# A change to a kernel

A Trainium2 kernel in raw Bass. Each change is traced through the code before it is run; then its result is given, and at the end why.

## The inputs

The reference program's inputs, by name, type and shape:

~~~text
x: float32 [128, 128, 384]
adj: bool [128, 128, 128]
L0_gnn_W: float32 [12, 384, 32]
L0_gnn_b: float32 [32]
L0_gnn_w_src: float32 [12, 32, 1]
L0_gnn_w_dst: float32 [12, 32, 1]
L0_gnn_H_w: float32 [384, 384]
L0_gnn_H_b: float32 [384]
L1_gnn_Wq: float32 [384, 384]
L1_gnn_bq: float32 [384]
L1_gnn_Wk: float32 [384, 384]
L1_gnn_bk: float32 [384]
L1_gnn_Wv: float32 [384, 384]
L1_gnn_bv: float32 [384]
L1_gnn_Wf: float32 [384, 384]
L1_gnn_bf: float32 [384]
~~~

## The kernel

This version passes the check below. Parts that the changes do not touch are left out, as marked.

~~~python
from contextlib import ExitStack
import concourse.bass as bass
from concourse import mybir
ALU = mybir.AluOpType
ACT = mybir.ActivationFunctionType
AX_X = mybir.AxisListType.X
F32 = mybir.dt.float32
BF16 = mybir.dt.bfloat16
F16 = mybir.dt.float16
I32 = mybir.dt.int32
RMAX = bass.bass_isa.ReduceOp.max
U8 = mybir.dt.uint8
P = 128
UNROLL = 4
EPS = 1e-5
MASKED0 = -999.0
NEG = -9e15
SLOPE = 0.2
PS = 1024.0
HS = 1024.0
W_TOP, V_TOP = 2.0 ** 13, 2.0 ** 5
W_H, W_G, W_Q, W_K, W_V, W_F, V0, V1, M_GB = range(9)
def program(nc, x, adj, W, b, w_src, w_dst, HwT, H_b, Wq, bq, Wk, bk, Wv, bv, Wf, bf, out):
    NB, N, D = x.shape
    E = b.shape[0]
    A = D // E
    HEADS = 6
    DH = D // HEADS
    KC = D // P
    HP = P // DH
    AB = 512 // N
    assert N == P and KC == 3 and A == 12 and E == 32 and HP == 2 and NB % UNROLL == 0
    SCALE = float(DH) ** -0.5
    with ExitStack() as ctx:
# ... lines 35 to 38 left out
        ident = sb("ident", [P, P])
        identb = sb("identb", [P, P], BF16)
# ... lines 41 to 46 left out
        fac = sb("fac", [P, 8])
        qkb = sb("qkb", [P, 2, KC])
        bvr = sb("bvr", [P, D])
        bfr = sb("bfr", [P, D])
        b0r = sb("b0r", [P, E])
        w_ds = sb("w_ds", [P, 2, D])
        sel_d = sb("sel_d", [96, A, P], BF16)
        one_s = sb("one_s", [96, A, P], BF16)
        sel_b = sb("sel_b", [96, P], BF16)
        hb = sb("hb", [96, D])
        hbp = sb("hbp", [96, D], BF16)
        hbr = sb("hbr", [96, D])
        hbm = sb("hbm", [96, D], BF16)
        mhalf = sb("mhalf", [P, 1])
        xin = sb("xin", [P, 4, D])
        adj8 = sb("adj8", [P, 4, N], U8)
        maskb = sb("maskb", [P, 4, N], BF16)
        h0 = sb("h0", [P, 4, D])
        xh = sb("xh", [P, 2, D])
        tg = sb("tg", [P, 2, D])
# ... lines 67 to 69 left out
        h0T = sb("h0T", [P, 2, 2, KC, N], F16)
        th = sb("th", [P, 2, D])
        ths = sb("ths", [P, 2, D])
        hs = sb("hs", [P, 2, A, E])
        hp32 = sb("hp32", [P, 2, A, E])
        hp = sb("hp", [P, 2, 2, A, E + 1], F16)
        sd32 = sb("sd32", [P, 2 * A])
        sdn = sb("sdn", [P, 2, 3, 32], BF16)
        sdp = sb("sdp", [96, 2, N], BF16)
        u2 = sb("u2", [P, 2, A, N])
        lk = sb("lk", [P, 2, A, N])
        p0 = sb("p0", [P, 2, A, N])
        p0T = sb("p0T", [P, 2, 2, A, N], F16)
        mx0 = sb("mx0", [P, 2, A])
        rd0 = sb("rd0", [P, 2, A])
# ... lines 85 to 88 left out
        x1 = sb("x1", [P, 2, D])
        x1b = sb("x1b", [P, 2, D])
        h1 = sb("h1", [P, 2, D])
        h1T = sb("h1T", [P, 2, 2, KC, N], F16)
        qkT = sb("qkT", [P, 2, 2, KC, N])
        vs = sb("vs", [P, 2, D])
        vp32 = sb("vp32", [P, 2, D])
        vp = sb("vp", [P, 2, 2, HEADS, DH + 1], F16)
        p1 = sb("p1", [P, 2, HP, KC, N])
        p1T = sb("p1T", [P, 2, 2, HP, KC, N], F16)
# ... lines 99 to 101 left out
        cx = sb("cx", [P, 2, D])
        cxT = sb("cxT", [P, 2, 2, KC, N], F16)
        outs = sb("outs", [P, 2, D])
        res = sb("res", [P, 2, D])
        bst = [sb(f"bst{i}", [P, 2, 6]) for i in range(2)]
        mv = [sb(f"mv{i}", [P, 2, 2]) for i in range(2)]
        ve = [sb(f"ve{i}", [P, 2, 1]) for i in range(2)]
        rstd = [sb(f"rstd{i}", [P, 2, 1]) for i in range(2)]
        nmr = [sb(f"nmr{i}", [P, 2, 1]) for i in range(2)]
# ... lines 111 to 125 stand in the diff
        setup_pool = sem("setup_pool")
        setup_dve = sem("setup_dve")
        maxima_done = sem("maxima_done")
        maxima_spread = sem("maxima_spread")
        scales_done = sem("scales_done")
        weights_done = sem("weights_done")
        x_loaded = [sem(f"x_loaded{i}") for i in range(4)]
        adj_loaded = [sem(f"adj_loaded{i}") for i in range(4)]
        stored = [sem(f"stored{i}") for i in range(2)]
        names = """bn0_done aggr0_done ve0_done rstd0_done nmr0_done h0_done xh_done mask_done
            h0T_mm h0T_done H_mm th_done hp_done gate_mm tg_done ths_done sd32_done sdhi_done sdr1_done
            sdmid_done sdlo_done sdT_mm sd_done h0Th_done h1Th_done cxTh_done z_mm u2a_done u2_done lka_done lk_done mx0a_done mx0_done p0a_done p0_done
            p0Ta_mm p0T_mm p0Tah_done p0Th_done p0Ta_done p0T_done p1Th_done hph_done hpl_done vh_done vl_done pv0_mm rd0_done feat_done fpos_done fexp_done elu_done eg_done x1_done sg_done hq_done hg_done c0_done
            bn1_done aggr1_done ve1_done rstd1_done nmr1_done h1_done x1b_done h1T_mm h1T_done qk_mm qk_done
            v_mm v_done sc_mm mx1_done mxn_done p1_done p1T_mm p1T_done pv1_mm rd1_done cx_done cxT_mm cxT_done
            out_mm hs_done vs_done outs_done res_done""".split()
        s = {n: sem(n) for n in names}
        def after(eng, name, g):
            if not isinstance(g, int) or 0 <= g < NB:
                eng.wait_ge(s[name], g + 1)
        def steps(eng, body):
# ... lines 147 to 150 left out
            with eng.Fori(2, NB // UNROLL - 1) as turn:
                for j in range(UNROLL):
                    body(turn * UNROLL + j, j, turn, lambda k: True)
# ... lines 154 to 157 left out
        def _(sp):
            def load(g, slot):
                sp.dma_start(xin[:, slot, :], x[g]).then_inc(x_loaded[slot], 16)
                sp.dma_start(adj8[:, slot, :], adj[g]).then_inc(adj_loaded[slot], 16)
            def on_rows(v, rows):
                return v.rearrange("(o n) -> o n", o=1).to_broadcast([rows, v.shape[0]])
            load(0, 0)
            for n, (dst, src) in enumerate([
# ... lines 166 to 170 left out
            def body(t, j, turn, live):
                if live(-2):
                    after(sp, "xh_done", t - 2)
                    after(sp, "mask_done", t - 2)
# ... lines 175 to 178 left out
            steps(sp, lambda t, j, turn, live: None if isinstance(t, int) and t < 0 else body(t, j, turn, live))
# ... lines 180 to 182 left out
        def _(pool):
            for n, m in enumerate((ident, identb, sel_d, one_s, sel_b)):
                nc.gpsimd.memset(m[:], 0.0).then_inc(setup_pool, 1)
            nc.gpsimd.memset(mhalf[:], -0.5).then_inc(setup_pool, 1)
            for m in (hp, vp):
# ... lines 188 to 191 left out
            for m in (ident, identb):
# ... lines 193 to 195 left out
            for r in range(3):
                for m, first in ((sel_d, 0), (one_s, A)):
                    nc.gpsimd.affine_select(out=m[:], in_=m[:], compare_op=ALU.not_equal, fill=1.0,
                                            base=-(32 * r + first), pattern=[[-1, A], [0, P]],
# ... lines 200 to 202 left out
                nc.gpsimd.affine_select(out=sel_b[:], in_=sel_b[:], compare_op=ALU.not_equal, fill=1.0,
                                        base=-32 * r, pattern=[[0, P]], channel_multiplier=1).then_inc(setup_pool, 1)
                count += 1
                pool.wait_ge(setup_pool, count)
            nc.gpsimd.memset(sdn[:], 0.0).then_inc(setup_pool, 1)
            pool.wait_ge(maxima_done, 1)
            nc.gpsimd.partition_all_reduce(wall[:], wmax[:], P, RMAX).then_inc(maxima_spread, 1)
            for n in (9, 10, 13):
# ... lines 211 to 216 stand in the diff
                    after(pool, "h0_done", t)
                    nc.gpsimd.tensor_tensor(xh[:, j % 2, :], xin[:, j, :], h0[:, j, :], ALU.add).then_inc(s["xh_done"], 1)
                if live(1):
                    g, i, k = t - 1, (j - 1) % 2, (j - 1) % 4
                    nc.gpsimd.tensor_scalar(sg[:, i, :], tg[:, i, :], 1.0, 0.5, ALU.add, ALU.mult).then_inc(s["sg_done"], 1)
                    nc.gpsimd.tensor_scalar(hq[:, i, :], h0[:, k, :], 1.0, 1.0, ALU.add, ALU.mult).then_inc(s["hq_done"], 1)
                    after(pool, "sg_done", g)
                    after(pool, "hq_done", g)
                    nc.gpsimd.tensor_tensor(hq[:, i, :], hq[:, i, :], sg[:, i, :], ALU.mult).then_inc(s["hg_done"], 1)
                    after(pool, "hg_done", g)
# ... lines 227 to 253 stand in the diff
                if live(0):
# ... lines 255 to 268 stand in the diff
                    if not isinstance(t, int) or t - 3 >= 2:
# ... lines 270 to 275 stand in the diff
            act.wait_ge(scales_done, 1)
            act.wait_ge(weights_done, 1)
            def body(t, j, turn, live):
                a, b_, c, d = t, t - 1, t - 2, t - 3
                i0, i1 = j % 2, (j + 1) % 2
# ... lines 281 to 297 stand in the diff
                    nc.scalar.activation(th[:, i0, :], ps[:, B_H, 0:D], ACT.Tanh,
                                         scale=inv[:, W_H:W_H + 1]).then_inc(s["th_done"], 1)
# ... lines 300 to 335 stand in the diff
                    after(act, "xh_done", t - 3)
# ... lines 337 to 356 stand in the diff
                    for h in range(HEADS):
                        n, m = h % 2, h // 2
# ... lines 359 to 367 stand in the diff
            count = 0
            def chain(instruction):
                nonlocal count
                count += 1
                instruction.then_inc(setup_dve, 1)
                dve.wait_ge(setup_dve, count)
            ts, tt, stt = nc.vector.tensor_scalar, nc.vector.tensor_tensor, nc.vector.scalar_tensor_tensor
            chain(nc.vector.memset(wmax[:], 0.0))
            for n, (col, src) in enumerate([(m, w32(m).rearrange("p c n -> p (c n)")) for m in range(6)]
                                           + [(M_GB, hb[:]), (V0, b0r[:]), (V1, bvr[:])]):
                dve.wait_ge(w_loaded[n], 16)
                last = nc.vector.tensor_reduce(wmax[0:src.shape[0], col:col + 1], src, AX_X, ALU.max,
                                               apply_absolute_value=True)
            last.then_inc(maxima_done, 1)
            dve.wait_ge(maxima_spread, 1)
            for dst, src in ((V0, W_H), (V1, W_V), (W_G, M_GB), (W_Q, W_K)):
# ... lines 384 to 388 left out
            chain(ts(scl[:, 0:6], scl[:, 0:6], W_TOP, None, ALU.mult))
            chain(ts(scl[:, 6:8], scl[:, 6:8], V_TOP, None, ALU.mult))
            chain(ts(inv[:, 0:6], wall[:, 0:6], 1.0 / (W_TOP * HS), None, ALU.mult))
            chain(ts(inv[:, 6:8], wall[:, 6:8], 1.0 / V_TOP, None, ALU.mult))
            for dst, f, other in ((W_H, inv, scl[:, V0:V0 + 1]), (W_V, inv, scl[:, V1:V1 + 1])):
                chain(tt(fac[:, dst:dst + 1], f[:, dst:dst + 1], other, ALU.mult))
            chain(stt(fac[:, W_F:W_F + 1], inv[:, W_F:W_F + 1], HS, inv[:, V1:V1 + 1], ALU.mult, ALU.mult))
            chain(ts(fac[:, W_G:W_G + 1], inv[:, W_G:W_G + 1], 0.5, None, ALU.mult))
            chain(ts(b0r[:], b0r[:], scl[:, V0:V0 + 1], None, ALU.mult))
            chain(ts(bvr[:], bvr[:], scl[:, V1:V1 + 1], None, ALU.mult))
# ... lines 399 to 401 left out
            chain(ts(hb[:], hb[:], scl[0:96, W_G:W_G + 1], HS, ALU.mult, ALU.mult))
            nc.vector.tensor_copy(hbp[:], hb[:]).then_inc(scales_done, 1)
            dve.wait_ge(scales_done, 1)
            chain(tt(hbr[:], hb[:], hbp[:], ALU.subtract))
            chain(nc.vector.tensor_copy(hbm[64:96], hbr[64:96]))
            chain(nc.vector.tensor_copy(hbp[32:64], hbr[32:64]))
            chain(tt(hbp[64:96], hbr[64:96], hbm[64:96], ALU.subtract))
            for m in range(6):
                chain(ts(whi[:, m], w32(m), scl[:, m:m + 1], None, ALU.mult))
                last = stt(wlo[:, m], w32(m), scl[:, m:m + 1], whi[:, m], ALU.mult, ALU.subtract)
            last.then_inc(weights_done, 1)
            def norm(k, src, g, i, between):
                nc.vector.bn_stats(bst[k][:, i, :], src).then_inc(s[f"bn{k}_done"], 1)
                after(dve, f"bn{k}_done", g)
                between()
                nc.vector.bn_aggr(mv[k][:, i, :], bst[k][:, i, :]).then_inc(s[f"aggr{k}_done"], 1)
                after(dve, f"aggr{k}_done", g)
                nc.vector.tensor_scalar(ve[k][:, i, :], mv[k][:, i, 1:2], EPS, None, ALU.add).then_inc(s[f"ve{k}_done"], 1)
            def norm_bias(k, g, i):
                after(dve, f"rstd{k}_done", g)
                nc.vector.scalar_tensor_tensor(nmr[k][:, i, :], mv[k][:, i, 0:1], -1.0, rstd[k][:, i, :],
                                               ALU.mult, ALU.mult).then_inc(s[f"nmr{k}_done"], 1)
            def low_part(name, low, source, scale, high, g):
                after(dve, f"{name}h_done", g)
                nc.vector.scalar_tensor_tensor(low, source, scale, high, ALU.mult,
                                               ALU.subtract).then_inc(s[f"{name}_done"], 1)
            pv1 = ps[:, B_PV1, 0:HEADS * (DH + 1)].rearrange("p (h e) -> p h e", e=DH + 1)
            def body(t, j, turn, live):
                a, b_, c, d = t, t - 1, t - 2, t - 3
                i0, i1 = j % 2, (j + 1) % 2
                if live(2):
                    pv = ps[:, B_PV0, 0:A * (E + 1)].rearrange("p (a e) -> p a e", e=E + 1)
                    after(dve, "pv0_mm", c)
                    nc.vector.reciprocal(rd0[:, i0, :], pv[:, :, E:E + 1]).then_inc(s["rd0_done"], 1)
                    after(dve, "rd0_done", c)
                    nc.vector.scalar_tensor_tensor(feat[:, i0, :].rearrange("p (a e) -> p a e", e=E), pv[:, :, 0:E],
                                                   inv[:, V0:V0 + 1], rd0[:, i0, :].unsqueeze(2).to_broadcast([P, A, E]),
                                                   ALU.mult, ALU.mult).then_inc(s["feat_done"], 1)
                    after(dve, "feat_done", c)
                    nc.vector.tensor_scalar(fpos[:, i0, :], feat[:, i0, :], 0.0, None, ALU.max).then_inc(s["fpos_done"], 1)
                if live(0):
                    low_part("h0T", h0T[:, i0, 1], bank(B_H0T), HS, h0T[:, i0, 0], a)
                if live(2):
                    after(dve, "fpos_done", c)
                    after(dve, "fexp_done", c)
                    nc.vector.scalar_tensor_tensor(eg[:, i0, :], fexp[:, i0, :], 1.0, fpos[:, i0, :], ALU.min,
                                                   ALU.add).then_inc(s["elu_done"], 1)
                    after(dve, "elu_done", c)
                    after(dve, "c0_done", c)
                    nc.vector.tensor_tensor(eg[:, i0, :], eg[:, i0, :], sg[:, i0, :], ALU.mult).then_inc(s["eg_done"], 1)
                    after(dve, "eg_done", c)
# ... lines 453 to 537 stand in the diff
            mm = nc.tensor.matmul
            pe.wait_ge(setup_pool, 21)
            pe.wait_ge(weights_done, 1)
            def transposes(dst, src):
                for c in range(KC):
                    last = nc.tensor.transpose(dst[:, c, :], src[:, c * P:(c + 1) * P], ident[:])
                return last
            def values_of(dst, pT, v):
                mm(dst, pT[:, 0, :], v[:, 0, :], start=True, stop=False)
                mm(dst, pT[:, 0, :], v[:, 1, :], start=False, stop=False)
                return mm(dst, pT[:, 1, :], v[:, 0, :], start=False, stop=True)
            def project(dst, name, xT, w, g, start=True):
                after(pe, f"{name}h_done", g)
                for c in range(KC):
                    for n, part in enumerate((whi, wlo)):
                        mm(dst, xT[:, 0, c, :], part[:, w, c, :], start=(start and c == 0 and n == 0), stop=False)
                after(pe, f"{name}_done", g)
                for c in range(KC):
                    last = mm(dst, xT[:, 1, c, :], whi[:, w, c, :], start=False, stop=(c == KC - 1))
                return last
# ... lines 558 to 592 stand in the diff
                            terms = [(part, x, k) for part, x in ((whi, 0), (wlo, 0), (whi, 1)) for k in range(KC)]
                            for n_, (part, x, k) in enumerate(terms):
                                last = mm(ps[:, B_QK + n, m * N:(m + 1) * N], part[:, w, k, m * P:(m + 1) * P],
# ... lines 596 to 618 stand in the diff
                        mm(bank(B_SC + n), identb[:], mk, start=True, stop=False)
                    for h in range(HEADS):
                        q = slice(DH * (h % 2), DH * (h % 2) + DH)
# ... lines 622 to 642 stand in the diff
                        last = values_of(ps[:, B_PV0, h * (E + 1):(h + 1) * (E + 1)],
                                         p0T[:, i1, :, h, :], hp[:, i1, :, h, :])
# ... lines 645 to 652 stand in the diff
           L1_gnn_Wk, L1_gnn_bk, L1_gnn_Wv, L1_gnn_bv, L1_gnn_Wf, L1_gnn_bf):
    import numpy as np
    import concourse.bacc as bacc
    from concourse import mybir as mb
    from concourse.bass_utils import run_bass_kernel_spmd
# ... lines 658 to 673 left out
    for name, v in arrays.items():
# ... lines 675 to 678 left out
    r = run_bass_kernel_spmd(nc, [{f"in_{k}": v for k, v in arrays.items()}], core_ids=[0])
    return r.results[0]["out_x"]
~~~

## The check

Each version is built for the chip and then run in the instruction-level simulator with its race detector on. The run must end, and the outputs must be finite and agree with the reference within bounds. A version can fail by a data race, a semaphore race, a deadlock, NaN or inf, wrong values, a read of memory that it has not written, or a refusal by the build. The simulator fills memory that was never written with NaN and refuses most reads of bytes that still belong to an earlier tile.

## Change 1, to the kernel above

~~~diff
--- before.py
+++ after.py
@@ -111,15 +111,15 @@
         ps = ctx.enter_context(nc.psum_tensor("ps", [P, 8, 512], F32))
         def bank(i, n=N, k=KC):
             return ps[:, i, 0:k * n].rearrange("p (c n) -> p c n", n=n)
-        B_H0T, B_GATE, B_H, B_SD, B_CTXT, B_OUT, B_PV1, B_PV0, B_H1T, B_V = 4, 4, 6, 3, 4, 0, 5, 5, 3, 7
-        B_P1T, B_QK, B_P0T, B_SC = 0, 1, 4, 0
+        B_H0T, B_GATE, B_H, B_SD, B_CTXT, B_OUT, B_PV1, B_PV0, B_H1T, B_V = 4, 4, 6, 2, 1, 5, 0, 5, 4, 6
+        B_P1T, B_QK, B_P0T, B_SC = 0, 0, (5, 6, 4), 0
         Z_BANKS = (2, 3, 7)
         def w32(m):
             return (u2, p0, lk)[m // 2][:, m % 2, 0:KC * D // N, :].rearrange("p a n -> p (a n)").rearrange(
                 "p (c n) -> p c n", n=D)
         p1T_banks = ps[:, B_P1T:B_P1T + 2, 0:KC * N].rearrange("p b (c n) -> p b c n", n=N)
-        p0T_banks = {"a": ps[:, B_P0T:B_P0T + 2, :].rearrange("p b (c n) -> p (b c) n", n=N),
-                     "": bank(B_P0T + 2, k=AB)}
+        p0T_banks = {"a": ps[:, B_P0T[0]:B_P0T[0] + 2, :].rearrange("p b (c n) -> p (b c) n", n=N),
+                     "": bank(B_P0T[2], k=AB)}
         heads_of = {"a": slice(0, 2 * AB), "": slice(2 * AB, A)}
         sdT_bank = ps[0:96, B_SD, 0:N // 2].bitcast(BF16)
         w_loaded = [sem(f"w_loaded{i}") for i in range(14)]
@@ -211,6 +211,27 @@
                 pool.wait_ge(w_loaded[n], 16)
             pool.wait_ge(scales_done, 1)
             def body(t, j, turn, live):
+                if live(0):
+                    after(pool, "th_done", t)
+                    after(pool, "sd32_done", t - 1)
+                    nc.gpsimd.tensor_tensor(ths[:], th[:, j % 2, :].unsqueeze(1).to_broadcast([P, 2, D]), w_ds[:],
+                                            ALU.mult).then_inc(s["ths_done"], 1)
+                if live(2):
+                    g, i = t - 2, (j - 2) % 2
+                    after(pool, "ve1_done", g)
+                    nc.gpsimd.tensor_tensor(rstd[1][:, i, :], ve[1][:, i, :], mhalf[:], ALU.pow).then_inc(s["rstd1_done"], 1)
+                if live(0):
+                    after(pool, "hs_done", t)
+                    nc.gpsimd.tensor_tensor(hp32[:, j % 2], hs[:, j % 2], b0r[:].unsqueeze(1).to_broadcast([P, A, E]),
+                                            ALU.add).then_inc(s["hp_done"], 1)
+                if live(-1):
+                    g, i, k = t + 1, (j + 1) % 2, (j + 1) % 4
+                    pool.wait_ge(adj_loaded[k], 16 * (turn + (1 if j == 3 else 0)) + 16)
+                    after(pool, "sc_mm", g - 4)
+                    after(pool, "ve0_done", g)
+                    nc.gpsimd.tensor_tensor(rstd[0][:, i, :], ve[0][:, i, :], mhalf[:], ALU.pow).then_inc(s["rstd0_done"], 1)
+                    nc.gpsimd.tensor_scalar(maskb[:, k, :], adj8[:, k, :], -1.0, -NEG, ALU.add,
+                                            ALU.mult).then_inc(s["mask_done"], 1)
                 if live(1):
                     after(pool, "tg_done", t - 1)
                 if live(0):
@@ -227,27 +248,6 @@
                     nc.gpsimd.tensor_tensor(c0[:, i, :], xh[:, i, :], hq[:, i, :], ALU.subtract).then_inc(s["c0_done"], 1)
                 if live(2):
                     g, i = t - 2, (j - 2) % 2
-                    after(pool, "ve1_done", g)
-                    nc.gpsimd.tensor_tensor(rstd[1][:, i, :], ve[1][:, i, :], mhalf[:], ALU.pow).then_inc(s["rstd1_done"], 1)
-                if live(0):
-                    after(pool, "th_done", t)
-                    after(pool, "sd32_done", t - 1)
-                    nc.gpsimd.tensor_tensor(ths[:], th[:, j % 2, :].unsqueeze(1).to_broadcast([P, 2, D]), w_ds[:],
-                                            ALU.mult).then_inc(s["ths_done"], 1)
-                if live(0):
-                    after(pool, "hs_done", t)
-                    nc.gpsimd.tensor_tensor(hp32[:, j % 2], hs[:, j % 2], b0r[:].unsqueeze(1).to_broadcast([P, A, E]),
-                                            ALU.add).then_inc(s["hp_done"], 1)
-                if live(-1):
-                    g, i, k = t + 1, (j + 1) % 2, (j + 1) % 4
-                    pool.wait_ge(adj_loaded[k], 16 * (turn + (1 if j == 3 else 0)) + 16)
-                    after(pool, "sc_mm", g - 4)
-                    after(pool, "ve0_done", g)
-                    nc.gpsimd.tensor_tensor(rstd[0][:, i, :], ve[0][:, i, :], mhalf[:], ALU.pow).then_inc(s["rstd0_done"], 1)
-                    nc.gpsimd.tensor_scalar(maskb[:, k, :], adj8[:, k, :], -1.0, -NEG, ALU.add,
-                                            ALU.mult).then_inc(s["mask_done"], 1)
-                if live(2):
-                    g, i = t - 2, (j - 2) % 2
                     after(pool, "x1_done", g)
                     after(pool, "res_done", g - 2)
                     nc.gpsimd.tensor_tensor(x1b[:, i, :], x1[:, i, :], bfr[:], ALU.add).then_inc(s["x1b_done"], 1)
@@ -255,14 +255,6 @@
                     after(pool, "hph_done", t)
                     nc.gpsimd.tensor_tensor(hp[:, j % 2, 1, :, 0:E], hp32[:, j % 2], hp[:, j % 2, 0, :, 0:E],
                                             ALU.subtract).then_inc(s["hpl_done"], 1)
-                if live(2):
-                    after(pool, "vs_done", t - 2)
-                    nc.gpsimd.tensor_tensor(vp32[:, j % 2, :], vs[:, j % 2, :], bvr[:], ALU.add).then_inc(s["v_done"], 1)
-                if live(2):
-                    after(pool, "vh_done", t - 2)
-                    nc.gpsimd.tensor_tensor(vp[:, j % 2, 1, :, 0:DH], vp32[:, j % 2, :].rearrange("p (h e) -> p h e", e=DH),
-                                            vp[:, j % 2, 0, :, 0:DH],
-                                            ALU.subtract).then_inc(s["vl_done"], 1)
                 if live(3):
                     after(pool, "x1b_done", t - 3)
                     after(pool, "outs_done", t - 3)
@@ -270,6 +262,14 @@
                         pool.wait_ge(stored[(j - 3) % 2], 32 * turn + 16 * ((j - 3) // 2))
                     nc.gpsimd.tensor_tensor(res[:, (j - 3) % 2, :], outs[:, (j - 3) % 2, :], x1b[:, (j - 3) % 2, :],
                                             ALU.add).then_inc(s["res_done"], 1)
+                if live(2):
+                    after(pool, "vs_done", t - 2)
+                    nc.gpsimd.tensor_tensor(vp32[:, j % 2, :], vs[:, j % 2, :], bvr[:], ALU.add).then_inc(s["v_done"], 1)
+                if live(2):
+                    after(pool, "vh_done", t - 2)
+                    nc.gpsimd.tensor_tensor(vp[:, j % 2, 1, :, 0:DH], vp32[:, j % 2, :].rearrange("p (h e) -> p h e", e=DH),
+                                            vp[:, j % 2, 0, :, 0:DH],
+                                            ALU.subtract).then_inc(s["vl_done"], 1)
             steps(pool, body)
         @block.scalar
         def _(act):
@@ -281,17 +281,6 @@
                 if live(2):
                     after(act, "feat_done", c)
                     nc.scalar.activation(fexp[:, i0, :], feat[:, i0, :], ACT.Exp).then_inc(s["fexp_done"], 1)
-                if live(1):
-                    after(act, "z_mm", b_)
-                    after(act, "lk_done", b_ - 2)
-                    after(act, "lka_done", b_ - 2)
-                    nc.scalar.mul(u2[:, i1, 2 * AB:A, :], bank(Z_BANKS[2], k=AB), SLOPE).then_inc(s["u2_done"], 1)
-                    nc.scalar.mul(u2[:, i1, 0:2 * AB, :],
-                                  ps[:, Z_BANKS[0]:Z_BANKS[0] + 2, :].rearrange("p b (c n) -> p (b c) n", n=N),
-                                  SLOPE).then_inc(s["u2a_done"], 1)
-                if live(3):
-                    after(act, "p1T_mm", d)
-                    nc.scalar.mul(p1T[:, i1, 0], p1T_banks, PS).then_inc(s["p1Th_done"], 1)
                 if live(0):
                     after(act, "H_mm", a)
                     after(act, "ths_done", a - 2)
@@ -300,36 +289,54 @@
                 if live(0):
                     nc.scalar.activation(hs[:, i0], ps[:, B_H, 0:D].rearrange("p (a e) -> p a e", e=E), ACT.Identity,
                                          scale=fac[:, W_H:W_H + 1]).then_inc(s["hs_done"], 1)
+                if live(0):
+                    after(act, "gate_mm", a)
+                    after(act, "sg_done", a - 2)
+                    nc.scalar.activation(tg[:, i0, :], ps[:, B_GATE, 0:D], ACT.Tanh,
+                                         scale=fac[:, W_G:W_G + 1]).then_inc(s["tg_done"], 1)
+                if live(3):
+                    after(act, "p1T_mm", d)
+                    nc.scalar.mul(p1T[:, i1, 0], p1T_banks, PS).then_inc(s["p1Th_done"], 1)
+                if live(1):
+                    after(act, "p0T_mm", b_ - 2)
+                    after(act, "mx0_done", b_)
+                    for h in range(2 * AB, A):
+                        last = nc.scalar.activation(p0[:, i1, h, :], lk[:, i1, h, :], ACT.Exp, bias=mx0[:, i1, h:h + 1])
+                    last.then_inc(s["p0_done"], 1)
+                if live(1):
+                    for part, heads in heads_of.items():
+                        after(act, f"p0T{part}_mm", b_)
+                        nc.scalar.mul(p0T[:, i1, 0, heads, :], p0T_banks[part], PS).then_inc(s[f"p0T{part}h_done"], 1)
+                if live(0):
+                    after(act, "sdT_mm", a)
+                    after(act, "z_mm", a - 2)
+                    nc.scalar.copy(sdp[:, i0, :], sdT_bank).then_inc(s["sd_done"], 1)
+                if live(3):
+                    after(act, "cxT_mm", d)
+                    nc.scalar.copy(cxT[:, i1, 0], bank(B_CTXT)).then_inc(s["cxTh_done"], 1)
                 if live(2):
                     after(act, "nmr1_done", c)
                     after(act, "h1T_mm", c - 2)
                     nc.scalar.activation(h1[:, i0, :], x1[:, i0, :], ACT.Relu, bias=nmr[1][:, i0, :],
                                          scale=rstd[1][:, i0, :]).then_inc(s["h1_done"], 1)
                 if live(0):
-                    after(act, "gate_mm", a)
-                    after(act, "sg_done", a - 2)
-                    nc.scalar.activation(tg[:, i0, :], ps[:, B_GATE, 0:D], ACT.Tanh,
-                                         scale=fac[:, W_G:W_G + 1]).then_inc(s["tg_done"], 1)
+                    after(act, "hp_done", a)
+                    nc.scalar.copy(hp[:, i0, 0, :, 0:E], hp32[:, i0]).then_inc(s["hph_done"], 1)
+                if live(3):
+                    after(act, "out_mm", d)
+                    nc.scalar.activation(outs[:, i1, :], ps[:, B_OUT, 0:D], ACT.Identity,
+                                         scale=fac[:, W_F:W_F + 1]).then_inc(s["outs_done"], 1)
+                if live(0):
+                    after(act, "z_mm", a)
+                    after(act, "lk_done", a - 2)
+                    after(act, "lka_done", a - 2)
+                    nc.scalar.mul(u2[:, i0, 2 * AB:A, :], bank(Z_BANKS[2], k=AB), SLOPE).then_inc(s["u2_done"], 1)
+                    nc.scalar.mul(u2[:, i0, 0:2 * AB, :],
+                                  ps[:, Z_BANKS[0]:Z_BANKS[0] + 2, :].rearrange("p b (c n) -> p (b c) n", n=N),
+                                  SLOPE).then_inc(s["u2a_done"], 1)
                 if live(2):
                     after(act, "h1T_mm", c)
                     nc.scalar.mul(h1T[:, i0, 0], bank(B_H1T), HS).then_inc(s["h1Th_done"], 1)
-                if live(0):
-                    after(act, "hp_done", a)
-                    nc.scalar.copy(hp[:, i0, 0, :, 0:E], hp32[:, i0]).then_inc(s["hph_done"], 1)
-                if live(3):
-                    after(act, "cxT_mm", d)
-                    nc.scalar.copy(cxT[:, i1, 0], bank(B_CTXT)).then_inc(s["cxTh_done"], 1)
-                if live(1):
-                    after(act, "p0T_mm", b_ - 2)
-                    for part, heads in heads_of.items():
-                        after(act, f"mx0{part}_done", b_)
-                        for h in range(heads.start, heads.stop):
-                            last = nc.scalar.activation(p0[:, i1, h, :], lk[:, i1, h, :], ACT.Exp, bias=mx0[:, i1, h:h + 1])
-                        last.then_inc(s[f"p0{part}_done"], 1)
-                if live(2):
-                    after(act, "v_mm", c)
-                    nc.scalar.activation(vs[:, i0, :], ps[:, B_V, 0:D], ACT.Identity,
-                                         scale=fac[:, W_V:W_V + 1]).then_inc(s["vs_done"], 1)
                 if live(-1):
                     after(act, "nmr0_done", t + 1)
                     after(act, "hq_done", t - 3)
@@ -337,20 +344,21 @@
                     nc.scalar.activation(h0[:, (j + 1) % 4, :], xin[:, (j + 1) % 4, :], ACT.Relu,
                                          bias=nmr[0][:, i1, :], scale=rstd[0][:, i1, :]).then_inc(s["h0_done"], 1)
                 if live(0):
-                    after(act, "sdT_mm", a)
-                    after(act, "z_mm", a - 2)
-                    nc.scalar.copy(sdp[:, i0, :], sdT_bank).then_inc(s["sd_done"], 1)
-                if live(3):
-                    after(act, "out_mm", d)
-                    nc.scalar.activation(outs[:, i1, :], ps[:, B_OUT, 0:D], ACT.Identity,
-                                         scale=fac[:, W_F:W_F + 1]).then_inc(s["outs_done"], 1)
+                    after(act, "p0T_mm", a - 2)
+                    after(act, "mx0a_done", a)
+                    for h in range(0, 2 * AB):
+                        last = nc.scalar.activation(p0[:, i0, h, :], lk[:, i0, h, :], ACT.Exp, bias=mx0[:, i0, h:h + 1])
+                    last.then_inc(s["p0a_done"], 1)
+                if live(2):
+                    after(act, "v_mm", c)
+                    nc.scalar.activation(vs[:, i0, :], ps[:, B_V, 0:D], ACT.Identity,
+                                         scale=fac[:, W_V:W_V + 1]).then_inc(s["vs_done"], 1)
                 if live(2):
                     after(act, "v_done", c)
                     nc.scalar.copy(vp[:, i0, 0, :, 0:DH], vp32[:, i0, :].rearrange("p (h e) -> p h e", e=DH)).then_inc(s["vh_done"], 1)
-                if live(1):
-                    for part, heads in heads_of.items():
-                        after(act, f"p0T{part}_mm", b_)
-                        nc.scalar.mul(p0T[:, i1, 0, heads, :], p0T_banks[part], PS).then_inc(s[f"p0T{part}h_done"], 1)
+                if live(-1):
+                    after(act, "h0T_mm", t + 1)
+                    nc.scalar.mul(h0T[:, i1, 0], bank(B_H0T), HS).then_inc(s["h0Th_done"], 1)
                 if live(2):
                     after(act, "mxn_done", c)
                     after(act, "p1T_mm", c - 2)
@@ -359,9 +367,6 @@
                         last = nc.scalar.activation(p1[:, i0, n, m, :], bank(B_SC + n)[:, m, :], ACT.Exp,
                                                     bias=mxn[:, i0, n, m:m + 1], scale=SCALE)
                     last.then_inc(s["p1_done"], 1)
-                if live(-1):
-                    after(act, "h0T_mm", t + 1)
-                    nc.scalar.mul(h0T[:, i1, 0], bank(B_H0T), HS).then_inc(s["h0Th_done"], 1)
             steps(act, body)
         @block.vector
         def _(dve):
@@ -453,85 +458,93 @@
                     after(dve, "x1b_done", c - 2)
                     after(dve, "h1_done", c - 2)
                     nc.vector.tensor_tensor(x1[:, i0, :], eg[:, i0, :], c0[:, i0, :], ALU.add).then_inc(s["x1_done"], 1)
-                def leaky_last():
-                    if live(1):
-                        after(dve, "u2_done", b_)
-                        after(dve, "p0_done", b_ - 2)
-                        nc.vector.scalar_tensor_tensor(lk[:, i1, 2 * AB:A, :], bank(Z_BANKS[2], k=AB), MASKED0,
-                                                       u2[:, i1, 2 * AB:A, :], ALU.max, ALU.max).then_inc(s["lk_done"], 1)
-                if live(2):
-                    after(dve, "x1_done", c)
-                    norm(1, x1[:, i0, :], c, i0, leaky_last)
-                else:
-                    leaky_last()
                 if live(3):
                     low_part("p1T", p1T[:, i1, 1], p1T_banks, PS, p1T[:, i1, 0], d)
-                if live(1):
-                    after(dve, "u2a_done", b_)
-                    after(dve, "p0_done", b_ - 2)
-                    nc.vector.scalar_tensor_tensor(
-                        lk[:, i1, 0:2 * AB, :],
-                        ps[:, Z_BANKS[0]:Z_BANKS[0] + 2, :].rearrange("p b (c n) -> p (b c) n", n=N), MASKED0,
-                        u2[:, i1, 0:2 * AB, :], ALU.max, ALU.max).then_inc(s["lka_done"], 1)
-                if live(2):
-                    norm_bias(1, c, i0)
+                if live(0):
+                    after(dve, "ths_done", a)
+                    nc.vector.tensor_reduce(sd32[:], ths[:].rearrange("p k (a e) -> p (k a) e", e=E), AX_X,
+                                            ALU.add).then_inc(s["sd32_done"], 1)
                 if live(3):
                     after(dve, "pv1_mm", d)
                     nc.vector.reciprocal(rd1[:, i1, :], pv1[:, :, DH:DH + 1]).then_inc(s["rd1_done"], 1)
+                if live(0):
+                    after(dve, "sd32_done", a)
+                    after(dve, "sdT_mm", a - 2)
+                    nc.vector.tensor_copy(sdn[:, i0, 0, 0:2 * A], sd32[:]).then_inc(s["sdhi_done"], 1)
+                if live(3):
                     after(dve, "rd1_done", d)
                     nc.vector.tensor_tensor(cx[:, i1, :].rearrange("p (h e) -> p h e", e=DH), pv1[:, :, 0:DH],
                                             rd1[:, i1, :].unsqueeze(2).to_broadcast([P, HEADS, DH]),
                                             ALU.mult).then_inc(s["cx_done"], 1)
+                if live(0):
+                    after(dve, "sdhi_done", a)
+                    nc.vector.tensor_tensor(sd32[:], sd32[:], sdn[:, i0, 0, 0:2 * A], ALU.subtract).then_inc(s["sdr1_done"], 1)
+                if live(2):
+                    after(dve, "x1_done", c)
+                    nc.vector.bn_stats(bst[1][:, i0, :], x1[:, i0, :]).then_inc(s["bn1_done"], 1)
+                if live(0):
+                    after(dve, "sdr1_done", a)
+                    nc.vector.tensor_copy(sdn[:, i0, 1, 0:2 * A], sd32[:]).then_inc(s["sdmid_done"], 1)
+                if live(2):
+                    after(dve, "bn1_done", c)
+                if live(0):
+                    after(dve, "sdmid_done", a)
+                    nc.vector.tensor_tensor(sdn[:, i0, 2, 0:2 * A], sd32[:], sdn[:, i0, 1, 0:2 * A], ALU.subtract).then_inc(s["sdlo_done"], 1)
+                if live(2):
+                    nc.vector.bn_aggr(mv[1][:, i0, :], bst[1][:, i0, :]).then_inc(s["aggr1_done"], 1)
+                    after(dve, "aggr1_done", c)
+                    nc.vector.tensor_scalar(ve[1][:, i0, :], mv[1][:, i0, 1:2], EPS, None, ALU.add).then_inc(s["ve1_done"], 1)
                 if live(1):
-                    after(dve, "lka_done", b_)
-                    nc.vector.tensor_reduce(mx0[:, i1, 0:2 * AB], lk[:, i1, 0:2 * AB, :], AX_X, ALU.max,
-                                            negate=True).then_inc(s["mx0a_done"], 1)
-                if live(2):
-                    low_part("h1T", h1T[:, i0, 1], bank(B_H1T), HS, h1T[:, i0, 0], c)
+                    low_part("p0Ta", p0T[:, i1, 1, heads_of["a"], :], p0T_banks["a"], PS, p0T[:, i1, 0, heads_of["a"], :], b_)
+                if live(2):
+                    norm_bias(1, c, i0)
                 if live(3):
                     low_part("cxT", cxT[:, i1, 1], bank(B_CTXT), 1.0, cxT[:, i1, 0], d)
-                def maximum_last():
+                def last_heads():
                     if live(1):
-                        after(dve, "lk_done", b_)
-                        nc.vector.tensor_reduce(mx0[:, i1, 2 * AB:A], lk[:, i1, 2 * AB:A, :], AX_X, ALU.max,
-                                                negate=True).then_inc(s["mx0_done"], 1)
+                        low_part("p0T", p0T[:, i1, 1, heads_of[""], :], p0T_banks[""], PS, p0T[:, i1, 0, heads_of[""], :], b_)
                 if live(-1):
                     k = (j + 1) % 4
                     dve.wait_ge(x_loaded[k], 16 * (turn + (1 if j == 3 else 0)) + 16)
-                    norm(0, xin[:, k, :], t + 1, i1, maximum_last)
+                    norm(0, xin[:, k, :], t + 1, i1, last_heads)
                 else:
-                    maximum_last()
+                    last_heads()
                 if live(-1):
                     norm_bias(0, t + 1, i1)
-                if live(0):
-                    hi, mid, lo = (sdn[:, i0, r, 0:2 * A] for r in range(3))
-                    after(dve, "ths_done", a)
-                    nc.vector.tensor_reduce(sd32[:], ths[:].rearrange("p k (a e) -> p (k a) e", e=E), AX_X,
-                                            ALU.add).then_inc(s["sd32_done"], 1)
-                    after(dve, "sd32_done", a)
-                    after(dve, "sdT_mm", a - 2)
-                    nc.vector.tensor_copy(hi, sd32[:]).then_inc(s["sdhi_done"], 1)
-                    after(dve, "sdhi_done", a)
-                    nc.vector.tensor_tensor(sd32[:], sd32[:], hi, ALU.subtract).then_inc(s["sdr1_done"], 1)
-                    after(dve, "sdr1_done", a)
-                    nc.vector.tensor_copy(mid, sd32[:]).then_inc(s["sdmid_done"], 1)
-                    after(dve, "sdmid_done", a)
-                    nc.vector.tensor_tensor(lo, sd32[:], mid, ALU.subtract).then_inc(s["sdlo_done"], 1)
+                if live(2):
+                    low_part("h1T", h1T[:, i0, 1], bank(B_H1T), HS, h1T[:, i0, 0], c)
+                if live(0):
+                    after(dve, "u2_done", a)
+                    after(dve, "p0_done", a - 2)
+                    nc.vector.scalar_tensor_tensor(lk[:, i0, 2 * AB:A, :], bank(Z_BANKS[2], k=AB), MASKED0,
+                                                   u2[:, i0, 2 * AB:A, :], ALU.max, ALU.max).then_inc(s["lk_done"], 1)
+                if live(0):
+                    after(dve, "u2a_done", a)
+                    after(dve, "p0_done", a - 2)
+                    nc.vector.scalar_tensor_tensor(
+                        lk[:, i0, 0:2 * AB, :],
+                        ps[:, Z_BANKS[0]:Z_BANKS[0] + 2, :].rearrange("p b (c n) -> p (b c) n", n=N), MASKED0,
+                        u2[:, i0, 0:2 * AB, :], ALU.max, ALU.max).then_inc(s["lka_done"], 1)
                 if live(2):
                     after(dve, "qk_mm", c)
                     nc.vector.scalar_tensor_tensor(qkT[:, i0, :, :, :],
                                                    ps[:, B_QK:B_QK + 2, 0:KC * N].rearrange("p b (c n) -> p b c n", n=N),
                                                    inv[:, W_Q:W_Q + 1], qkb[:].unsqueeze(3).to_broadcast([P, 2, KC, N]),
                                                    ALU.mult, ALU.add).then_inc(s["qk_done"], 1)
+                if live(0):
+                    after(dve, "lka_done", a)
+                    nc.vector.tensor_reduce(mx0[:, i0, 0:2 * AB], lk[:, i0, 0:2 * AB, :], AX_X, ALU.max,
+                                            negate=True).then_inc(s["mx0a_done"], 1)
+                if live(0):
+                    after(dve, "lk_done", a)
+                    nc.vector.tensor_reduce(mx0[:, i0, 2 * AB:A], lk[:, i0, 2 * AB:A, :], AX_X, ALU.max,
+                                            negate=True).then_inc(s["mx0_done"], 1)
                 if live(2):
                     scores = ps[:, B_SC:B_SC + 2, 0:KC * N].rearrange("p b (c n) -> p b c n", n=N)
                     after(dve, "sc_mm", c)
                     nc.vector.tensor_reduce(mx1[:, i0, :, :], scores, AX_X, ALU.max).then_inc(s["mx1_done"], 1)
                     after(dve, "mx1_done", c)
                     nc.vector.tensor_scalar(mxn[:, i0, :, :], mx1[:, i0, :, :], -SCALE, None, ALU.mult).then_inc(s["mxn_done"], 1)
-                if live(1):
-                    for part, heads in heads_of.items():
-                        low_part(f"p0T{part}", p0T[:, i1, 1, heads, :], p0T_banks[part], PS, p0T[:, i1, 0, heads, :], b_)
             steps(dve, body)
         @block.tensor
         def _(pe):
@@ -558,35 +571,62 @@
             def body(t, j, turn, live):
                 a, b_, c, d = t, t - 1, t - 2, t - 3
                 i0, i1 = j % 2, (j + 1) % 2
+                if live(0):
+                    after(pe, "vs_done", t - 3)
+                    project(ps[:, B_H, 0:D], "h0T", h0T[:, i0], W_H, a).then_inc(s["H_mm"], 1)
+                if live(0):
+                    mm(ps[:, B_GATE, 0:D], sel_b[:], hbp[:], start=True, stop=False)
+                    project(ps[:, B_GATE, 0:D], "h0T", h0T[:, i0], W_G, a, start=False).then_inc(s["gate_mm"], 1)
                 if live(3):
                     after(pe, "p1_done", d)
                     for h in range(HEADS):
                         last = nc.tensor.transpose(bank(B_P1T + h % 2)[:, h // 2, :], p1[:, i1, h % 2, h // 2, :], ident[:])
                     last.then_inc(s["p1T_mm"], 1)
-                if live(0):
-                    project(ps[:, B_H, 0:D], "h0T", h0T[:, i0], W_H, a).then_inc(s["H_mm"], 1)
-                if live(0):
-                    mm(ps[:, B_GATE, 0:D], sel_b[:], hbp[:], start=True, stop=False)
-                    project(ps[:, B_GATE, 0:D], "h0T", h0T[:, i0], W_G, a, start=False).then_inc(s["gate_mm"], 1)
+                if live(1):
+                    after(pe, "p0a_done", b_)
+                    after(pe, "feat_done", c)
+                    after(pe, "hs_done", a)
+                    for h in range(A):
+                        if h == 2 * AB:
+                            after(pe, "p0_done", b_)
+                            after(pe, "tg_done", a)
+                        last = nc.tensor.transpose(bank(B_P0T[h // AB], k=AB)[:, h % AB, :], p0[:, i1, h, :], ident[:])
+                        if h == 2 * AB - 1:
+                            last.then_inc(s["p0Ta_mm"], 1)
+                    last.then_inc(s["p0T_mm"], 1)
                 if live(3):
                     after(pe, "p1T_done", d)
                     after(pe, "vl_done", d)
-                    after(pe, "feat_done", c)
                     for h in range(HEADS):
                         last = values_of(ps[:, B_PV1, h * (DH + 1):(h + 1) * (DH + 1)],
                                          p1T[:, i1, :, h % 2, h // 2, :], vp[:, i1, :, h, :])
                     last.then_inc(s["pv1_mm"], 1)
+                if live(0):
+                    after(pe, "sdlo_done", a)
+                    after(pe, "lka_done", t - 1)
+                    nc.tensor.transpose(sdT_bank, sdn[:, i0].rearrange("p r m -> p (r m)"), identb[:]).then_inc(s["sdT_mm"], 1)
+                if live(0):
+                    after(pe, "sd_done", a)
+                    after(pe, "mask_done", a)
+                    after(pe, "lk_done", t - 1)
+                    mk = maskb[:, j, :].unsqueeze(1).to_broadcast([P, AB, N])
+                    for n, z in enumerate(Z_BANKS):
+                        zb = bank(z, k=AB)
+                        mm(zb, sdp[:, i0, :], one_s[:, n * AB:(n + 1) * AB, :], start=True, stop=False)
+                        mm(zb, identb[:], mk, start=False, stop=False)
+                        for h in range(AB):
+                            last = mm(zb[:, h, :], sel_d[:, n * AB + h, :], sdp[:, i0, :], start=False, stop=(h == AB - 1))
+                    last.then_inc(s["z_mm"], 1)
+                if live(3):
+                    after(pe, "cx_done", d)
+                    transposes(bank(B_CTXT), cx[:, i1, :]).then_inc(s["cxT_mm"], 1)
                 if live(2):
                     after(pe, "h1_done", c)
-                    after(pe, "lka_done", t - 1)
+                    after(pe, "p0T_done", b_)
                     transposes(bank(B_H1T), h1[:, i0, :]).then_inc(s["h1T_mm"], 1)
-                if live(2):
-                    after(pe, "lk_done", t - 1)
-                    project(ps[:, B_V, 0:D], "h1T", h1T[:, i0], W_V, c).then_inc(s["v_mm"], 1)
-                if live(3):
-                    after(pe, "cx_done", d)
-                    after(pe, "tg_done", t)
-                    transposes(bank(B_CTXT), cx[:, i1, :]).then_inc(s["cxT_mm"], 1)
+                if live(3):
+                    after(pe, "p0Ta_done", b_)
+                    project(ps[:, B_OUT, 0:D], "cxT", cxT[:, i1], W_F, d).then_inc(s["out_mm"], 1)
                 if live(2):
                     for n, w in enumerate((W_Q, W_K)):
                         for m in range(KC):
@@ -596,23 +636,10 @@
                                           h1T[:, i0, x, k, :], start=(n_ == 0),
                                           stop=(n_ == 3 * KC - 1))
                     last.then_inc(s["qk_mm"], 1)
-                if live(3):
-                    project(ps[:, B_OUT, 0:D], "cxT", cxT[:, i1], W_F, d).then_inc(s["out_mm"], 1)
-                if live(0):
-                    after(pe, "sdlo_done", a)
-                    nc.tensor.transpose(sdT_bank, sdn[:, i0].rearrange("p r m -> p (r m)"), identb[:]).then_inc(s["sdT_mm"], 1)
-                if live(1):
-                    after(pe, "p0a_done", b_)
-                    after(pe, "hs_done", a)
-                    for h in range(A):
-                        if h == 2 * AB:
-                            after(pe, "p0_done", b_)
-                        last = nc.tensor.transpose(bank(B_P0T + h // AB, k=AB)[:, h % AB, :], p0[:, i1, h, :], ident[:])
-                        if h == 2 * AB - 1:
-                            last.then_inc(s["p0Ta_mm"], 1)
-                    last.then_inc(s["p0T_mm"], 1)
-                if live(2):
-                    after(pe, "outs_done", t - 3)
+                if live(2):
+                    after(pe, "p0T_done", b_)
+                    project(ps[:, B_V, 0:D], "h1T", h1T[:, i0], W_V, c).then_inc(s["v_mm"], 1)
+                if live(2):
                     after(pe, "qk_done", c)
                     mk = maskb[:, (j - 2) % 4, :].unsqueeze(1).to_broadcast([P, KC, N])
                     for n in range(HP):
@@ -622,21 +649,10 @@
                         last = mm(bank(B_SC + h % 2)[:, h // 2, :], qkT[q, i0, 0, h // 2, :], qkT[q, i0, 1, h // 2, :],
                                   start=False, stop=(h >= HEADS - HP))
                     last.then_inc(s["sc_mm"], 1)
-                if live(0):
-                    after(pe, "sd_done", a)
-                    after(pe, "mask_done", a)
-                    after(pe, "vs_done", t - 2)
-                    mk = maskb[:, j, :].unsqueeze(1).to_broadcast([P, AB, N])
-                    for n, z in enumerate(Z_BANKS):
-                        zb = bank(z, k=AB)
-                        mm(zb, sdp[:, i0, :], one_s[:, n * AB:(n + 1) * AB, :], start=True, stop=False)
-                        mm(zb, identb[:], mk, start=False, stop=False)
-                        for h in range(AB):
-                            last = mm(zb[:, h, :], sel_d[:, n * AB + h, :], sdp[:, i0, :], start=False, stop=(h == AB - 1))
-                    last.then_inc(s["z_mm"], 1)
                 if live(1):
                     after(pe, "p0Ta_done", b_)
                     after(pe, "hpl_done", b_)
+                    after(pe, "outs_done", d)
                     for h in range(A):
                         if h == 2 * AB:
                             after(pe, "p0T_done", b_)
@@ -645,8 +661,6 @@
                     last.then_inc(s["pv0_mm"], 1)
                 if live(-1):
                     after(pe, "h0_done", t + 1)
-                    after(pe, "tg_done", t)
-                    after(pe, "p0T_done", b_)
                     transposes(bank(B_H0T), h0[:, (j + 1) % 4, :]).then_inc(s["h0T_mm"], 1)
             steps(pe, body)
 def kernel(x, adj, L0_gnn_W, L0_gnn_b, L0_gnn_w_src, L0_gnn_w_dst, L0_gnn_H_w, L0_gnn_H_b, L1_gnn_Wq, L1_gnn_bq,
~~~

### Trace

1. The diff, in order.
   - Bank map: SD 3 to 2, CTXT 4 to 1, OUT 0 to 5, PV1 5 to 0, H1T 3 to 4, V 7 to 6, QK 1 to 0, P0T to (5, 6, 4). H0T, GATE 4, H 6, PV0 5, P1T 0-1, SC 0-1 and Z (2, 3, 7) stay.
   - Pool: ths, rstd1, hp, rstd0 and mask move to the front; res moves before vp32 and vl.
   - Scalar: u2 and the first eight p0 heads move one turn earlier (`live(0)`, index i0); the rest is reordered.
   - Vector: lk, lka, mx0a and mx0 move to `live(0)`; the sd32 chain is interleaved with layer 1; norm(1) is inlined; the p0T low parts move forward.
   - Tensor: new order H, gate, p1T, p0T, pv1, sdT, z, cxT, h1T, out, qk, V, sc, pv0, h0T, with waits moved or dropped.

2. Banks 0 and 1 in a middle turn t=10. p1T(7) waits `p1_done`, d, so sc(7)'s readers mx1 and p1 are finished. pv1(7) into bank 0 waits `p1T_done`, which follows p1Th. cxT(7) into bank 1 waits `cx_done`. qk(8) overwrites pv1 and cxT: cx_done(7) was already awaited, and `project(... "cxT" ...)` for out waits cxTh_done and cxT_done before qk. sc(8) waits `qk_done`. Every occupant is drained.

3. Bank 2, 3, 7. sdT(10) goes over z(9) in bank 2: `after(pe, "lka_done", t - 1)` covers lka, and lka itself waited u2a. z(10) waits sd_done(10), the only reader of sdT, and `lk_done` t-1 for bank 7. While lk reads bank 7, ScalarE may read 2 and 3 for u2a; those are other banks, and lka waits u2a_done. This matters because the Trainium skill's PSUM page counts even two reads of one bank and quadrant as a collision.

4. Bank 4. gate(10) follows H(10), whose project waits h0Th and h0T_done. The third p0T group waits `tg_done` a at h=8. h1T(8) waits p0T_done(9). h0T(11) lost its waits on tg_done and p0T_done: is it open? With live(2), the V project has waited h1T_done(8). At t=1, pv0(0) waits p0T_done(0). At t=0 neither runs; the remaining wait is h0_done(1), posted by a ScalarE instruction issued after tg(0). The Trainium skill calls ScalarE strict FIFO, and h0_done(1) therefore comes after tg(0)'s read. Closed.

5. Bank 5. p0T(9) waits `feat_done` c = 8, the last reader of pv0(8). out(7) waits p0Ta_done(9). pv0(9) waits outs_done(7). At the tail t=NB+1, p0T is absent and the out wait is out of range; out(NB-2) goes over pv0(NB-1). h1T before it waited h1_done(NB-1), which depends on x1 and feat of NB-1. At t=NB+2, out(NB-1) goes over out(NB-2): p1T waited p1_done(NB-1), and p1 is issued on ScalarE after outs(NB-2) in turn NB+1. Closed.

6. Bank 6. H(10) waits `vs_done` t-3 = 7, V's reader from turn 9. p0T heads 4..7 wait hs_done(10), behind th on the same engine. V(8) waits p0T_done(9), and p0Ta_done was awaited at out. At t=NB no H runs, so nothing waits vs_done(NB-3) by name, and p0a(NB-1) is issued before vs. Does p0T(NB-1) race it? `after(pe, "p1_done", d)` stands before p0T on this queue, d = NB-3, and p1(NB-3) comes after vs(NB-3) on ScalarE. At t=NB+1, V(NB-1) waits h1Th_done(NB-1), issued after vs(NB-2). Held in both.

7. SBUF of the moved layer-0 stages. u2[i0] waits lk_done and lka_done a-2. lk[i0] waits p0_done a-2 = 8, posted in ScalarE turn 9, after p0a(8) in turn 8. p0 heads 0..7 at a wait `p0T_mm` a-2, transposed in turn 9; heads 8..11 at b_ wait b_-2. mx0[i0] is rewritten only after p0_done a-2. The first p0a(0) waits mx0a_done(0), which waits lka_done(0), so all is written before read. These buffers also stage weights; ScalarE waited weights_done.

8. hp has no direct reuse wait. hph(10) overwrites hp[0], read by pv0(8) in PE turn 9. ScalarE's p0T evacuation in turn 10, now before hph, waits p0Ta_mm(9) from PE turn 10. The skill says MATMULs complete in program order, so pv0(8) is over. hpl waits hph_done, so its half inherits this. p0T[i1] is covered the same way. outs[i1] against res two items back: hp_done(a), or rstd1 through nmr1, precedes outs; at NB+2 the v_done(NB-1) wait from turn NB+1 serves.

9. sd32 chain: reduce, hi, subtract, mid, subtract, each with its wait; sdhi waits `sdT_mm` a-2; PE waits sdlo_done. The inlined norm keeps x1_done, bn1_done and aggr1_done waits. Pool's ths waits sd32_done t-1. sg and c0 slots are rewritten after the pool waited ve1_done(t-2), which follows eg and x1 of t-3 on VectorE.

10. Is there a cycle in turn 10? H and gate need last turn's h0T; th, hs and tg follow; p1T, p1Th and p1T low; p0(9) needs mx0(9) from turn 9; p0T(9); pool ths then sd32; pv1 needs vl(7) from turn 9; sdlo, sdT, sdp, z. VectorE reaches cx, ve1, nmr1 (pool rstd1), then cxT low, after cxT, which needs only z and cx. ScalarE does h1, hph, then outs, whose out needs p0Ta, p0T_done for h1T, and cxT low. VectorE's norm_bias(0) needs pool rstd0, behind hp. Then u2, h1Th, h1T low, lk, lka, qk, mx0a, mx0; V, vs, vp32, vh; sc, mx1; pv0 needs hpl, which needs hph; h0T(11), h0Th, p1. Pool's res needs outs, earlier than vs on ScalarE. No link points back. At t=-1 only norm0, rstd0, mask, h0, h0T and h0Th run, in order.

11. Values and legality: bank 5-6 are adjacent for the joined view, 4 takes heads 8..11 in both transposes and `bank(B_P0T[2])`. Each accumulation group in a bank finishes before the next start=True. GpSimd operands stay in SBUF. Scales are unchanged.

12. The riskiest access is the tail p0T(NB-1) into bank 6 over V(NB-3); the p1_done(NB-3) wait at p1T closes it. Lines left out hold the exact load distance and the pipeline ends, but nothing printed points to a fault. The forecast is a pass.

Verdict before the run: it passes the check (chance of passing: 88 in 100).

### Result

The version read memory that it had not written, or went out of bounds.

~~~text
RuntimeError: Attempt to read data for sbuf tensor h1T (id: 59) accessed memory that's uninitialized
~~~

## Trying a fix

The message says that an instruction read bytes of SBUF tensor `h1T` that nothing had written yet. Only two printed PE stages read it: the Q/K loop and the V `project`. `project` waits `h1Th_done` and `h1T_done` before its matmuls; the Q/K loop has no wait of its own. Before the change V came first in the queue and covered both. The change put Q/K ahead of V, so at t=2 PE issues `h1T_mm` and then Q/K on `h1T[:, i0]`, while ScalarE's `h1Th_done` copy and VectorE's low part may not have run. A repair can wait for `h1T_done` c before the first Q/K matmul. VectorE posts it after waiting `h1Th_done`, so one wait covers both halves and the new order stays. The other moved projections carry their own waits.

~~~diff
--- before.py
+++ after.py
@@ -629,4 +629,5 @@
                     project(ps[:, B_OUT, 0:D], "cxT", cxT[:, i1], W_F, d).then_inc(s["out_mm"], 1)
                 if live(2):
+                    after(pe, "h1T_done", c)
                     for n, w in enumerate((W_Q, W_K)):
                         for m in range(KC):
~~~

With the wait, both halves of `h1T` for item c are written before Q/K reads them, in every turn. The new risk is a deadlock: VectorE's low part needs `h1T_mm`, `cxT_mm`, `rstd0_done` and ScalarE's copy, which follows `outs` and `u2`; all their PE producers stand before Q/K, and none needs `qk_mm` of this turn. What remains is a second fault hidden behind the first, in the dense reuse of banks 0, 1 and 4 to 6. Chance of passing: 89 in 100.

The patched version passed the check.

The run confirms that one wait on `h1T_done` covers both halves and that no second fault or deadlock shows in the check; the patched version was not run on a chip. The patch cures the fault and keeps Q/K ahead of V. It gives up one overlap: the first six terms of Q/K read only half 0, so `h1Th_done` there and `h1T_done` before the first `(whi, 1)` term would also serve.

## Why change 1 failed

The rule comes from the code and the Trainium skill's overview page: engines synchronise only through semaphores, so a matmul is ordered after another engine's write only by a wait in its own queue. Before the change, the waits inside V's `project` stood ahead of the Q/K block and covered it too.

A chip would be harmed (not run): later turns could read the h1T of two items earlier, giving wrong scores.

The trace in hindsight. No step checked qk's operands. Step 2 visited qk only as a writer of banks 0 and 1 ("qk(8) overwrites pv1 and cxT"), and said nothing of its input. Listing the waits that moved with V's `project`, whose body is printed, would have shown what qk lost.

Step 10 lists h1T low before qk. That is VectorE's queue order for its evacuation of the Q/K banks; no line of the failing version makes the tensor engine's qk matmuls wait for h1T low. Step 4 says "With live(2), the V project has waited h1T_done(8)". That is true and serves h0T, but the V project stands after qk, so the wait comes too late for qk.

Step 12 ranked a bank 6 tail access as the riskiest, which was not the deciding place. Its claim that nothing printed points to a fault is false: the unguarded qk block is printed.

To carry over. When a block is moved behind another on the same engine, list the waits it carries, including those inside a helper such as `project`, and check whether the block now ahead reads data that only those waits covered; try the first trip, where optional blocks between them are absent.
